# A change to a kernel

A Trainium2 kernel in raw Bass. Each change is traced through the code before it is run; then its result is given, and at the end why.

## The inputs

From the reference program:

~~~python
kernel_name = 'mk_prb_d1_jaxref_r8_83dc16'
~~~

The reference program's inputs, by name, type and shape:

~~~text
L0_attn_hidden_states: float32 [4, 1024, 256]
L0_attn_w_q: float32 [256, 256]
L0_attn_w_k: float32 [256, 256]
L0_attn_w_v: float32 [256, 256]
L0_attn_w_o: float32 [256, 256]
L0_attn_eg_w1: float32 [64, 256]
L0_attn_eg_b1: float32 [64]
L0_attn_eg_w2: float32 [1, 64]
L0_attn_eg_b2: float32 [1]
L0_attn_memory_gate: float32 [16]
L0_attn_fine_memories: float32 [4, 16, 16, 16]
L0_attn_fine_memory_norms: float32 [4, 16, 16]
L0_ffn_gate_weight: float32 [8, 256]
L0_ffn_w_gate: float32 [8, 176, 256]
L0_ffn_w_up: float32 [8, 176, 256]
L0_ffn_w_down: float32 [8, 256, 176]
L0_ffn_sw_gate: float32 [352, 256]
L0_ffn_sw_up: float32 [352, 256]
L0_ffn_sw_down: float32 [256, 352]
~~~

## The kernel

This version passes the check below. Parts that the changes do not touch are left out, as marked.

~~~python
import numpy as np
import concourse.bass as bass
from concourse import mybir
from collections import Counter
from contextlib import ExitStack
F32 = mybir.dt.float32
F32R = mybir.dt.float32r
BF16 = mybir.dt.bfloat16
I32 = mybir.dt.int32
ALU = mybir.AluOpType
ACT = mybir.ActivationFunctionType
AX = mybir.AxisListType
P = 128
B, SEQ, H = 4, 1024, 256
T = B * SEQ
NTA = T // P
NT = SEQ // P
NS = 2
ST = SEQ // NS
TS = ST // P
KC = H // P
NH, HD, NM = 16, 16, 4
HH = NH // KC
HE = HD + 1
# ... lines 25 to 31 left out
EPS = 1e-6
LN_EPS = 1e-5
NP = NH // 2
PP = NP // KC
MV = NM * (HD + 1) + HE
CF = NM * 2 * HD
CC = CF + 2 * HD
WN = CC + 2 * (NM + 1)
# ... lines 40 to 49 left out
W_PIECE = WUP // B
D_PIECE = E * 2 * H // B
def places(nc, scope):
    def sb(name, shape, dt=F32):
        return scope.enter_context(nc.sbuf_tensor(name, shape, dt))
# ... lines 55 to 63 left out
def chain(eng, done, before=0):
    links = [0]
    def link(ins):
        links[0] += 1
        ins.then_inc(done, 1)
        eng.wait_ge(done, before + links[0])
    return link, links
def since(eng, signal, count):
    if count > 0:
        eng.wait_ge(signal, count)
# ... lines 74 to 76 left out
def tokens_phase(nc, d, c, w):
    with ExitStack() as scope:
        sb, bank, sem = places(nc, scope)
# ... lines 80 to 89 left out
        stage_w, stage_d = c["mem_rows"][:, 0:W_PIECE], c["mem_rows"][:, 0:D_PIECE]
# ... lines 91 to 135 left out
        s_stw, s_std, s_tick, s_tail, s_tailed, s_neg = (
            sem("t_stw"), sem("t_std"), sem("t_tick"), sem("t_tail"), sem("t_tailed"), sem("t_neg"))
        s_ident, s_first = sem("t_ident"), [sem(f"t_first{h}") for h in range(NS)]
        s_x = [[sem(f"t_x{u}{h}") for h in range(NS)] for u in range(2)]
        s_sc = [sem(f"t_sc{u}") for u in range(2)]
        s_bst, s_hst, s_ready = c["s_bst"], c["s_hst"], sem("t_ready")
        s_st, s_mv, s_rstd, s_xn = sem("t_st"), sem("t_mv"), sem("t_rstd"), sem("t_xn")
# ... lines 143 to 149 left out
        s_wh, s_wl, s_dve, s_pool = sem("t_wh"), sem("t_wl"), sem("t_dve"), sem("t_pool")
        s_qk, s_elu, s_sum = sem("t_qk"), sem("t_elu"), sem("t_sum")
        s_v, s_vout, s_vst = sem("t_v"), sem("t_vout"), sem("t_vst")
# ... lines 153 to 170 left out
        def _(sp):
            def half(h):
                return slice(h * TS, (h + 1) * TS)
            def tokens(b, signals):
                for h in range(NS):
                    since(sp, s_bst[h], 16 * (b - 1))
                    sp.dma_start(x_in[b % 2][:, half(h), :], x_tok[b, :, half(h), :]).then_inc(signals[h], 16)
# ... lines 178 to 183 left out
            def store_base(b, s):
                sp.wait_ge(s_base, b * 2 * NS + 2 * (s + 1))
                sp.dma_start(base_d[b * NS + s, :, :, :], x_in[b % 2][:, half(s), :]).then_inc(s_bst[s], 16)
            def stage_down(b):
                to = stage_d.rearrange("p (e f n) -> p e f n", f=2, n=H)
                source = d["wd_all"][:, b * D_PIECE:(b + 1) * D_PIECE].rearrange("p (e f n) -> p e f n", f=2, n=H)
                head = P - FC
                sp.dma_start(to[0:FC, :, 0, :], source[:, :, 0, :]).then_inc(s_std, 16)
                sp.dma_start(to[FC:P, :, 0, :], source[0:head, :, 1, :]).then_inc(s_std, 16)
                sp.dma_start(to[0:FT, :, 1, :], source[head:FC, :, 1, :]).then_inc(s_std, 16)
                sp.dma_start(to[FD:FD + FT, :, 1, :], source[head:FC, :, 1, :]).then_inc(s_std, 16)
# ... lines 195 to 198 left out
            def store_values(b, s):
                sp.wait_ge(s_vout, 2 * NS * b + 2 * (s + 1))
                sp.dma_start(d["v"][b, :, half(s), :, :], v_half[:, :, :, :]).then_inc(s_vst, 16)
# ... lines 202 to 208 left out
            tokens(1, s_x[1])
            for b in range(B):
                since(sp, s_wl, 2 * b)
                sp.dma_start(stage_w, d["w_up"][:, b * W_PIECE:(b + 1) * W_PIECE]).then_inc(s_stw, 16)
                if b:
                    store_base(b - 1, 1)
                if b and b + 1 < B:
                    tokens(b + 1, s_x[(b + 1) % 2])
                store_values(b, 0)
                sp.wait_ge(s_wl, 2 * b + 1)
                stage_down(b)
# ... lines 220 to 228 stand in the diff
            sp.wait_ge(s_tailed, 16 * E)
            sp.wait_ge(s_ready, 1)
            for j in range(UNROLL):
                at = sp.value_load(c["start"][0:1, j:j + 1], min_val=0, max_val=E * REGION - P)
                sp.dma_start(c["xg"][j], d["rows"][bass.ds(at, P), :]).then_inc(c["s_ga"][j], 16)
            store_base(B - 1, 1)
# ... lines 235 to 237 left out
        def _(pe):
            pe.wait_ge(s_ident, 16)
            def rows_T(b, s):
                pe.wait_ge(s_xn, b * NT + (s + 1) * TS)
                for kc in range(KC):
                    if s:
                        pe.wait_ge(s_xl, b * NS * KC + kc + 1)
# ... lines 245 to 247 left out
                    for j in range(TS):
                        mm = pe.transpose(ps_a[kc][:, j * P:(j + 1) * P],
                                          xn[b % 2][:, s * TS + j, kc * P:(kc + 1) * P], c["ident"][:, :])
                    mm.then_inc(s_xT, 1)
            def hidden(b, k):
                s, f = STEPS[k]
                sup = slice(s * ST, (s + 1) * ST)
# ... lines 255 to 259 left out
                for kc in range(KC):
                    mm = three(pe, ps_g[k % 2][0:rows, :],
                               [sg[i][:, kc, f * P:f * P + rows] for i in range(2)],
                               [xT[i][:, kc, sup] for i in range(2)], kc == 0, kc == KC - 1)
# ... lines 264 to 266 left out
                for kc in range(KC):
                    mm = three(pe, ps_u[k % 2][0:rows, :],
                               [su[i][:, kc, f * P:f * P + rows] for i in range(2)],
                               [xT[i][:, kc, sup] for i in range(2)], kc == 0, kc == KC - 1)
                mm.then_inc(s_u, 1)
            def values(b, s, pair):
# ... lines 273 to 283 left out
                mm.then_inc(s_v, 1)
# ... lines 285 to 332 left out
            for b in range(B):
# ... lines 334 to 337 left out
                if b == 0:
                    pe.wait_ge(s_ones, 1)
                    for m in range(KC):
                        mm = pe.matmul(ps_y[1][:, 0:NM], c["before"][:, :], c["norms"][:, m, :],
# ... lines 342 to 366 left out
        def _(act):
            act.dma_start(*c["loads"][0]).then_inc(s_ident, 16)
            for to, source in c["loads"][1:]:
                act.dma_start(to, source).then_inc(c["s_load"], 16)
            def shared_high(n):
# ... lines 372 to 378 stand in the diff
                for t in range(h * TS, (h + 1) * TS):
                    act.activation(xn[b % 2][:, t, :], x_in[b % 2][:, t, :], ACT.Identity,
                                   bias=shift[:, t:t + 1], scale=rstd[:, t:t + 1]).then_inc(s_xn, 1)
            def xT_high(b, s):
                for kc in range(KC):
                    act.wait_ge(s_xT, b * NS * KC + s * KC + kc + 1)
                    act.activation(xT[0][:, kc, s * ST:(s + 1) * ST], ps_a[kc][:, :],
                                   ACT.Copy).then_inc(s_xh, 1)
            def silu_of(b, k):
# ... lines 388 to 393 left out
                if f == 2:
                    ins = act.activation(silu[SF[2]:SF[2] + E, s, :],
                                         ps_g[k % 2][SF[2]:SF[2] + E, :], ACT.Copy)
                ins.then_inc(s_silu, 1)
            def high(b, k):
# ... lines 399 to 401 left out
                act.activation(hT[0][0:SF[f], HSLOT[s, f], :], silu[0:SF[f], k % 2, :], ACT.Copy).then_inc(s_hh, 1)
            def logits_out(b, s):
                act.wait_ge(s_lgT, b * NS + s + 1)
                since(act, s_slot, b)
                act.activation(logit[:, s * TS:(s + 1) * TS, :],
                               ps_a[s][:, 0:TS * E].rearrange("p (t e) -> p t e", e=E),
                               ACT.Copy).then_inc(s_lg, 1)
            def values_out(b, s, pair):
                act.wait_ge(s_v, 2 * NS * b + 2 * s + pair + 1)
                since(act, s_vst, 16 * (NS * b + s))
                act.activation(v_half[:, 2 * pair:2 * pair + 2, :, 0:HD], ps_y[pair][:, :]
                               .rearrange("p (t h e) -> p t h e", t=2, e=HD), ACT.Copy).then_inc(s_vout, 1)
# ... lines 414 to 428 left out
            for b in range(B):
                xT_high(b, 1)
                if b == 0:
                    act.wait_ge(s_wq, 16)
                    act.activation(w["wqkv"][0][:, :], st_q, ACT.Copy).then_inc(s_wqh, 1)
# ... lines 434 to 447 left out
                act.wait_ge(s_stw, 16 * (b + 1))
                act.activation(w["wb"][0][:, b * W_PIECE:(b + 1) * W_PIECE], stage_w, ACT.Copy).then_inc(s_wh, 1)
                values_out(b, 1, 0)
# ... lines 451 to 460 stand in the diff
                elu(b, 1)
                high(b, 5)
                for i in range(2, NQ):
# ... lines 464 to 473 left out
        def _(dve):
# ... lines 475 to 478 left out
            dve.memset(v_half[:, :, :, HD:HE], 1.0)
            dve.memset(neg[:, :], -1.0)
            dve.memset(half_neg[:, :], -0.5).then_inc(s_neg, 1)
            def norm_stats(b, tiles, n):
                for t in tiles:
                    ins = dve.bn_stats(stats[:, t, :], x_in[b % 2][:, t, :])
                ins.then_inc(s_st, 1)
                dve.wait_ge(s_st, n + 1)
                dve.memset(tick, 0.0)
# ... lines 488 to 498 stand in the diff
                dve.tensor_tensor(parts[1], st, parts[0].bitcast(F32), ALU.subtract).then_inc(s_swl, 1)
            def xT_low(b, s):
                for kc in range(KC):
                    sup = slice(s * ST, (s + 1) * ST)
                    dve.wait_ge(s_xh, b * NS * KC + s * KC + kc + 1)
                    dve.tensor_tensor(xT[1][:, kc, sup], ps_a[kc][:, :],
                                      xT[0][:, kc, sup].bitcast(F32), ALU.subtract).then_inc(s_xl, 1)
            def constants():
                dve.wait_ge(c["s_load"], (c["n_load"] - 1) * 16)
                dve.tensor_scalar(c["region"][:, :], c["region"][:, :], float(REGION) / T, None, ALU.mult)
                dve.tensor_reduce(c["parity"][:, :], c["same_head"][:, :].rearrange("p (g r) -> p r g", r=2),
                                  AX.X, ALU.add)
                dve.tensor_copy(before_bf[:, :], c["before"][:, :]).then_inc(s_pro, 1)
# ... lines 512 to 529 left out
            def table_blocks():
                def per_block(x):
                    return x.unsqueeze(1).broadcast_to([P, NI, x.shape[1]])
                dve.wait_ge(s_sc[0], B // 2 * SCATTERED)
                table(dve.tensor_tensor(ge[:, :, :], blk[:, :].unsqueeze(2).broadcast_to([P, NI, E]),
                                       per_block(first[:, 0:E]), ALU.is_ge))
                dve.tensor_tensor(tmp[:, :, 0:E - 1], ge[:, :, 1:E], per_block(count_f[:, 0:E - 1]), ALU.mult)
                table(dve.tensor_reduce(blk_e[:, :], ge[:, :, :], AX.X, ALU.add))
                table(dve.tensor_reduce(blk_first[:, :], tmp[:, :, 0:E - 1], AX.X, ALU.add))
                table(dve.scalar_tensor_tensor(start[:, :], blk_e[:, :], float(REGION // P), blk[:, :],
                                              ALU.mult, ALU.add))
                table(dve.tensor_tensor(start[:, :], start[:, :], blk_first[:, :], ALU.subtract))
                table(dve.tensor_scalar(start[:, :], start[:, :], -float(REGION // P), float(P), ALU.add, ALU.mult))
                dve.tensor_copy(c["start"][:, :], start[:, :]).then_inc(s_ready, 1)
            def table_words():
                table(dve.memset(e_f[:, 0:2], 0.0))
                table(dve.tensor_scalar(e_f[:, 2:NI + 2], blk_e[:, :], -1.0, None, ALU.add))
                passes = NI // UNROLL
                digit = [e_f[:, j:j + (passes - 1) * UNROLL + 1:UNROLL] for j in range(UNROLL + 2)]
                table(dve.tensor_copy(pack[:, :], digit[UNROLL + 1]))
                for j in reversed(range(UNROLL + 1)):
                    table(dve.scalar_tensor_tensor(pack[:, :], pack[:, :], float(E), digit[j], ALU.mult, ALU.add))
                table(dve.tensor_copy(c["pack"][:, :], pack[:, :]))
            def token_shifts():
                table(dve.scalar_tensor_tensor(c["run"][:, :], first[:, 0:E], float(P), c["region"][:, :],
                                              ALU.mult, ALU.subtract))
                table(dve.tensor_scalar(c["run"][:, :], c["run"][:, :], float(2 * P), None, ALU.add))
# ... lines 557 to 574 left out
            def sums(b, i):
                s, what, j = PROJ[i]
                to = halves[:, half_slot(b, s, what)[0], j, :]
# ... lines 578 to 581 left out
                else:
                    dve.scalar_tensor_tensor(to, to, 1.0, ps_proj[i % 4][:, :], ALU.min, ALU.add).then_inc(s_sum, 1)
# ... lines 584 to 611 left out
            def slots(b):
# ... lines 613 to 615 left out
                link(dve.tensor_tensor(pos[:, :, :], ps_a[0][:, 0:NT * E]
                                       .rearrange("p (t e) -> p t e", e=E),
                                       c["run"][:, :].unsqueeze(1).broadcast_to([P, NT, E]), ALU.add))
                dve.tensor_tensor(c["run"][:, :], ps_a[0][:, NT * E:(NT + 1) * E], c["run"][:, :],
                                  ALU.add).then_inc(s_pos, 1)
                link(dve.tensor_tensor(pos[:, :, :], pos[:, :, :],
                                       c["region"][:, :].unsqueeze(1).broadcast_to([P, NT, E]), ALU.add))
                dve.tensor_tensor(r_b[:, :, :], picks[0], pos[:, :, :], ALU.mult)
                link(dve.tensor_tensor(r_c[:, :, :], picks[1], pos[:, :, :], ALU.mult))
                dve.tensor_reduce(slot_f[:, 0, :], r_b[:, :, :], AX.X, ALU.add)
                link(dve.tensor_reduce(slot_f[:, 1, :], r_c[:, :, :], AX.X, ALU.add))
# ... lines 627 to 629 left out
            for h in range(NS):
                dve.wait_ge(s_first[h], 16)
                norm_stats(0, range(h * TS, (h + 1) * TS), h)
# ... lines 633 to 635 left out
            for b in range(B):
# ... lines 637 to 643 left out
                if b == 0:
                    dve.wait_ge(s_nsum, 1)
                    table(dve.tensor_copy(c["nsum"][:, 0:NM], ps_y[1][:, 0:NM]))
                    table(dve.tensor_reduce(c["nsum"][:, NM:NM + 1], c["nsum"][:, 0:NM], AX.X, ALU.add))
                    dve.tensor_scalar(c["alive"][:, :], c["nsum"][:, :], EPS, None, ALU.is_ge)
# ... lines 649 to 652 left out
                low(b, 0)
                first_choice(b)
                rows_of(b, 2)
# ... lines 656 to 673 stand in the diff
                at = slice(b * D_PIECE, (b + 1) * D_PIECE)
                dve.tensor_tensor(w["wd"][1][:, at], stage_d, w["wd"][0][:, at].bitcast(F32),
# ... lines 676 to 681 stand in the diff
                sums(b, 1)
                low(b, 5)
                for i in range(2, NQ):
                    sums(b, i)
                    if b + 1 == B and i == 5:
                        residual(b, 0)
# ... lines 688 to 697 stand in the diff
            link, _ = chain(pool, s_pool)
            def scale_and_shift(tiles, n):
                pool.wait_ge(s_mv, n + 1)
                link(pool.tensor_tensor(rstd[:, tiles], meanvar[:, tiles, 1], ln_eps[:, tiles], ALU.add))
# ... lines 702 to 721 stand in the diff
                        pool.indirect_dma_start(
                            d["rows"], bass.IndirectOffsetOnAxis(ap=slot_i[u][:, k, t:t + 1], axis=0),
                            xn[u][:, t, :], None).then_inc(s_sc[u], 16)
def experts_phase(nc, d, c, w):
    with ExitStack() as scope:
        sb, bank, sem = places(nc, scope)
# ... lines 728 to 749 left out
        total_w = c["mem_rows"][:, NP * WN:NP * WN + NTA]
        block = scope.enter_context(nc.Block(no_gpsimd_drain=True))
        @block.sync
        def _(sp):
# ... lines 754 to 757 left out
            fetch(slice(UNROLL, UNROLL + 1), 0)
# ... lines 759 to 826 left out
        def _(act):
            def high_tokens(q):
                act.activation(xb[q][0][:, :, :], ps_x[q][:, 0:H].rearrange("p (k n) -> p k n", k=KC),
                               ACT.Copy).then_inc(s_xh, 1)
# ... lines 831 to 834 left out
            def blocks(it):
                for u in range(UNROLL):
# ... lines 837 to 844 left out
                    act.activation(hb[o][:, :, :], ps_h[o][:, 0:2 * P].rearrange("p (k n) -> p k n", k=2),
                                   ACT.Copy).then_inc(s_hh, 1)
# ... lines 847 to 892 left out
        def _(pool):
            for signal, count in start_at:
                pool.sem_inc(signal, count)
            for signal in s_yst:
                pool.sem_inc(signal, 16)
# ... lines 898 to 923 left out
            for q in range(PP):
                for r in range(2):
                    rows = slice((2 * q + r) * HD, (2 * q + r + 1) * HD)
                    for at, n, name in ((0, NM * HD, "mem"), (NM * HD, NM, "mem_norms")):
                        source = d[name].rearrange("p (g n) -> p g n", g=NP)[64 * r:64 * r + HD, q:NP:PP, :]
                        pool.dma_start(raw[rows, :, at:at + n], source).then_inc(s_mem, 16)
            fine, norms_ = raw[:, :, 0:NM * HD], raw[:, :, NM * HD:NM * (HD + 1)]
            coarse_m, coarse_n = raw[:, :, NM * (HD + 1):MV - 1], raw[:, :, MV - 1:MV]
            pool.wait_ge(s_mem, 16 * 2 * 2 * PP)
# ... lines 933 to 942 left out
            for r in range(2):
                to = [(of_fine[:, :, n, r, :], slice(n * HD, (n + 1) * HD)) for n in range(NM)]
# ... lines 945 to 960 left out
            for i, (to, source, signal) in enumerate(ahead):
                pool.wait_ge(s_xT, 24 + 8 * i)
                pool.dma_start(to, source).then_inc(signal, 16)
def attention_order():
    order = [("mask", 0, 0, r) for r in range(2)] + [("norms", 0, 0, j) for j in range(NB3)]
    tiles = [(b, t) for b in range(B) for t in range(NT)]
    for i, (b, t) in enumerate(tiles):
# ... lines 968 to 993 left out
        order.append(("local", b, t, 0))
# ... lines 995 to 1000 left out
    last = B - 1
    order += [("rows", last, NT - 1, 0), ("outT", last, NT - 2, 0), ("rest", last, NT - 1, 0),
              ("oproj", last, NT - 2, 0), ("outT", last, NT - 1, 0), ("oproj", last, NT - 1, 0)]
# ... lines 1004 to 1009 stand in the diff
NO_BANK = ("weights", "qmean", "mexp", "mask", "fine", "rest", "rows", "fold", "state", "coef")
RING = [x for x in ATT_ORDER if x[0] not in NO_BANK]
TURN = {use: n for n, use in enumerate(RING)}
def attention_phase(nc, d, c, w):
    with ExitStack() as scope:
        sb, bank_, sem = places(nc, scope)
        sqT, skT, v_of, alive = c["sqT"], c["skT"], c["v1"], c["alive"]
        halves = c["halves"][:, :, :, :].rearrange("p i k n -> p (i k n)")
        sq_of = [sqT[:, :, :], halves[:, 0:KC * SEQ].rearrange("p (k n) -> p k n", k=KC)]
        causal, s_causal = sb("causal_s", [P, CH]), sem("a_causal")
        masked = [sb(f"masked{r}", [P, KC, SEQ]) for r in range(2)]
        keep, gate = c["keep"], sb("gate_s", [P, NH])
        half_b2 = sb("half_b2", [P, 1])
# ... lines 1023 to 1029 stand in the diff
        probs = sb("probs", [P, PP, 4, CH])
        k_tok = sb("k_tok", [P, H])
        state = [sb(f"state{h}", [P, KC, HH * HE]) for h in range(3)]
        den = sb("den", [P, NH])
        rn_of = [sb(f"rn{q}", [P, NP, NM + 1, 2]) for q in range(2)]
        local, coarseT = c["mem_rows"][:, NM * H:(NM + 1) * H], sb("coarseT", [P, KC, P])
        coarse_of = [sb(f"coarse{q}", [P, H]) for q in range(2)]
        hid, e_t = sb("hid", [G1, P]), sb("e_t", [P, 2])
        coef, coef_c = sb("coef", [P, NP, NM, 2]), sb("coef_c", [P, NH])
        rest = sb("rest", [P, H])
        prod_of = [x.rearrange("p (g n e) -> p g n e", g=NP, n=NM)
                   for x in (c["mem_rows"][:, 0:NM * H], sb("prod2", [P, NM * H])[:, :])]
        att = sb("att", [P, H])
        attT = [sb(f"attT{q}", [P, KC, P]) for q in range(2)]
        yg = [sb(f"yg{i}", [P, TOP, H]) for i in range(GATHERS)]
        tick_a = sb("tick_a", [P, 1])
        total = sb("total", [P, NT, H])
        ring = [bank_(f"a_ring{i}") for i in range(NR)]
        sums = bank_("a_sums")
        s_pdve = sem("a_pdve")
        s_dve, s_pool = sem("a_dve"), sem("a_pool")
        s_tick, s_qtot = sem("a_tick"), sem("a_qtot")
        s_ga = [sem(f"a_ga{i}") for i in range(GATHERS)]
        s_q, s_k, s_v = c["s_q"], c["s_k"], c["s_v"]
        def queries_there(eng, b):
            if b == 0:
                eng.wait_ge(c["s_q0"], 16 * KC)
            else:
                eng.wait_ge(s_q[b % 2], 16 * KC * ((b + 1) // 2))
# ... lines 1059 to 1063 left out
        def values_there(eng, b):
            if b == 0:
                eng.wait_ge(c["s_v0"], 16 * NS)
            else:
                eng.wait_ge(s_v[b % 2], 16 * NS * ((b + 1) // 2))
        s_bx, s_out = ([sem(f"a_{n}{s}") for s in range(NS)] for n in ("bx", "out"))
        s_yc, s_ysum, s_sum = sem("a_yc"), sem("a_ysum"), sem("a_sum")
        ready = {name: sem(f"a_ps_{name}") for name in
                 ("mean", "norms", "keys", "scores", "outT", "coarseT",
                  "hidden", "values", "local", "gate", "state", "oproj")}
        s_valT = sem("a_valT")
        s_mask = sem("a_mask")
        s_with = sem("a_with")
# ... lines 1077 to 1082 left out
        stage_times = {
            "mean": 1, "norms": NB3 * NT, "keys": NT, "scores": 4 * NT, "outT": NT, "coarseT": NT, "hidden": NT,
            "values": 2 * NT, "local": NT, "gate": NT, "state": STATES, "oproj": NT}
        last_reader = {
            "mean": s_mean, "norms": s_with,
            "keys": s_ktok, "scores": s_probs, "outT": s_attT, "coarseT": s_coarseT, "hidden": s_hid,
            "values": s_valT, "local": s_local, "gate": s_e, "oproj": s_sum}
# ... lines 1090 to 1102 left out
        out_v = d["out"].rearrange("(b s t p) c -> b s p t c", s=NS, t=TS, p=P)
        block = scope.enter_context(nc.Block(no_gpsimd_drain=True))
        @block.sync
        def _(sp):
            def half(s):
                return slice(s * TS, (s + 1) * TS)
            def load_base(b, s):
                since(sp, s_out[s], 16 * b)
                sp.dma_start(total[:, half(s), :], base_src[b, :, half(s), :]).then_inc(s_bx[s], 16)
            def store(b, s):
                since(sp, s_sum, b * NT + (s + 1) * TS)
                sp.dma_start(out_v[b, s, :, :, :], total[:, half(s), :]).then_inc(s_out[s], 16)
            def load_keys(b, s):
                sup = slice(s * ST, (s + 1) * ST)
                since(sp, ready["keys"], (b - 1) * NT + (s + 1) * TS)
# ... lines 1118 to 1128 stand in the diff
            load_base(0, 0)
            for b in range(B):
                if b:
# ... lines 1132 to 1140 left out
            for tiles in (slice(TS, NT - 1), slice(NT - 1, NT)):
                since(sp, s_sum, (B - 1) * NT + tiles.stop)
                sp.dma_start(out_v[B - 1, 1, :, tiles.start - TS:tiles.stop - TS, :], total[:, tiles, :]
# ... lines 1144 to 1147 left out
        def _(pe):
            def walk(items):
                for item in items:
# ... lines 1151 to 1154 left out
                    tok = slice(t * P, (t + 1) * P)
                    if what in ("scores", "norms", "values") and j:
                        continue
                    ps = use_bank(pe, item) if what != "state" else sums
                    if what == "mean":
                        since(pe, s_qmean, 1)
                        for i in range(B):
                            for m in range(KC):
                                at = (i * KC + m) * NM * HH
                                mm = pe.matmul(ps[:, at:at + NM * HH], qmean[:, i * KC + m, :],
                                               norm_bd[:, m, :, :, :], start=True, stop=True)
                    elif what == "norms":
                        if t == 0:
                            queries_there(pe, b)
                        to = [ps] + [use_bank(pe, (what, b, n, i)) for i in range(1, NB3)]
                        for m in range(KC):
                            for q in range(PP):
# ... lines 1172 to 1174 left out
                                if m == KC - 1:
                                    mm.then_inc(ready["norms"], 1)
# ... lines 1177 to 1182 left out
                    elif what == "scores":
                        since(pe, s_mask, b * NS * 2 + (t // TS + 1) * 2)
                        to = [ps] + [use_bank(pe, (what, b, n, i)) for i in range(1, PP)]
                        for i in range(4):
                            for h in range(2):
                                of = slice(t * P + h * CH, t * P + (h + 1) * CH)
                                for q in range(PP):
# ... lines 1190 to 1193 left out
                                    if i == 3 and h:
                                        mm.then_inc(ready["scores"], 1)
# ... lines 1196 to 1215 left out
                    elif what == "values":
                        to = [ps, use_bank(pe, (what, b, n, 1))]
                        for n_done, g in enumerate((0, 2, 1, 3)):
                            if n_done % 2 == 0:
                                since(pe, s_probs, b * NT * 4 + t * 4 + n_done + 2)
                            for h in range(2):
# ... lines 1222 to 1226 left out
                                if g == 3:
                                    mm.then_inc(ready["values"], 1)
# ... lines 1229 to 1253 left out
                    elif what == "state":
# ... lines 1255 to 1264 left out
                        else:
                            for m in range(KC):
                                for q in range(PP):
                                    at = m * P + 32 * q
                                    first = m * HH + 2 * q
                                    mm = pe.matmul(ps[32 * q:32 * (q + 1), first * HE:(first + 2) * HE],
                                                   k_tok[of, at:at + 32], v_of[of, b % 2, t, first:first + 2, :],
                                                   start=False, stop=True, skip_group_check=True)
                    mm.then_inc(ready[what], 1)
            walk(ATT_ORDER)
        @block.scalar
        def _(act):
            def walk(items):
                for item in items:
                    what, b, n, j = item
                    t = n
                    if what == "mask":
                        keys_there(act, b, n)
                        since(act, ready["scores"], (b - 1) * 4 * NT + (n + 1) * 4 * TS)
                        half = slice(n * ST, (n + 1) * ST)
                        act.activation(masked[j][:, :, half], skT[:, :, half], ACT.Copy,
# ... lines 1286 to 1294 left out
                    if what == "rows":
# ... lines 1296 to 1298 left out
                        for k in range(TOP):
                            ins = act.activation(rows[:, k, :], rows[:, k, :], ACT.Copy,
                                                 scale=c["cw"][:, k, tile:tile + 1])
                        ins.then_inc(s_yc, 1)
                        continue
                    ps = bank((what, b, n, j))
# ... lines 1305 to 1311 stand in the diff
                        since(act, ready["state"], b * STATES + 2 * t)
                        act.activation(k_tok[:, :], ps[:, 0:H], ACT.Copy).then_inc(s_ktok, 1)
                    elif what == "outT":
                        since(act, ready["oproj"], b * NT + t - 1)
                        act.activation(attT[t % 2][:, :, :], ps[:, 0:H].rearrange("p (k n) -> p k n", k=KC),
                                       ACT.Copy).then_inc(s_attT, 1)
                    elif what == "coarseT":
                        since(act, ready["hidden"], b * NT + t)
                        act.activation(coarseT[:, :, :], ps[:, 0:H].rearrange("p (k n) -> p k n", k=KC),
                                       ACT.Copy).then_inc(s_coarseT, 1)
                    elif what == "hidden":
                        since(act, ready["gate"], b * NT + t)
                        act.activation(hid[:, :], ps[0:G1, 0:P], ACT.Relu, bias=c["b1"][:, 0:1]).then_inc(s_hid, 1)
                    elif what == "values":
                        since(act, ready["local"], b * NT + t)
                        act.activation(valT[:, :, j * CH:(j + 1) * CH], ps[:, 0:4 * CH].rearrange("p (g n) -> p g n", g=4),
                                       ACT.Copy).then_inc(s_valT, 1)
                    elif what == "gate":
                        since(act, s_rest, b * NT + t)
                        act.activation(e_t[:, 0:1], ps[:, 0:1], ACT.Tanh,
                                       bias=half_b2[:, 0:1], scale=0.5).then_inc(s_e, 1)
            walk(ATT_ORDER)
# ... lines 1334 to 1339 stand in the diff
            link(dve.tensor_scalar(keep[:, :], gate[:, :], -1.0, 1.0, ALU.mult, ALU.add))
            link(dve.tensor_scalar(keep[:, :], keep[:, :], 1e-30, None, ALU.max))
            link(dve.reciprocal(over_keep[:, :], keep[:, :]))
            link(dve.tensor_scalar(half_gate[:, :], gate[:, :], 0.5, None, ALU.mult))
            for m in range(KC):
                for i in range(NM):
                    dve.tensor_tensor(norm_bd[:, m, :, i, :],
                                      c["same_head"][:, :].rearrange("p (g r) -> p g r", r=2),
                                      c["norms"][:, m, i:i + 1].unsqueeze(2).broadcast_to([P, PP, 2]), ALU.mult)
            def walk(items):
                link, _ = chain(dve, s_dve)
                for item in items:
# ... lines 1352 to 1356 left out
                    rn, coarse = rn_of[t % 2], coarse_of[t % 2]
# ... lines 1358 to 1365 left out
                    elif what == "mean":
# ... lines 1367 to 1369 left out
                        since(dve, ready["mean"], 1)
                        dve.tensor_copy(mw[:, :, :, :, :].rearrange("p b g n r -> p (b g n r)"),
                                        ps[:, 0:B * KC * NM * HH]).then_inc(s_mean, 1)
                        since(dve, s_mean, 1)
                        link(dve.tensor_reduce(both_m[0], by_memory, AX.X, ALU.max))
                        dve.tensor_tensor(all_m, all_m, both_m[0].unsqueeze(2).broadcast_to([P, B * NP, NM, 2]),
                                          ALU.subtract).then_inc(s_mx, 1)
                    elif what == "weights":
                        since(dve, s_mexp, 1)
                        link(dve.tensor_reduce(both_m[0], by_memory, AX.X, ALU.add))
                        link(dve.reciprocal(both_m[1], both_m[0]))
                        link(dve.tensor_tensor(mw_m[:, 0, :, :, :], mw_m[:, 1, :, :, :],
                                               half_gate[:, :].rearrange("p (g r) -> p g r", r=2).unsqueeze(1)
                                               .broadcast_to([P, B, NP, 2]), ALU.mult))
                        link(dve.tensor_tensor(all_m, all_m, both_m[0].unsqueeze(2).broadcast_to([P, B * NP, NM, 2]),
                                               ALU.mult))
                        link(dve.tensor_tensor(all_m, all_m, alive[:, 0:NM].unsqueeze(1).unsqueeze(3)
                                               .broadcast_to([P, B * NP, NM, 2]), ALU.mult))
                    elif what == "norms":
                        if j < NB3 - 1:
# ... lines 1390 to 1397 stand in the diff
                        dve.tensor_tensor(coarse[:, :].rearrange("p (g r e) -> p g r e", r=2, e=HD),
                                          both[:, :, CF:CC].rearrange("p g (r e) -> p g r e", e=HD),
                                          rn[:, :, NM, :].unsqueeze(3).broadcast_to([P, NP, 2, HD]),
                                          ALU.mult).then_inc(s_coarse, 1)
                    elif what == "scores":
                        if (b, t, j) == (0, 0, 0):
                            dve.wait_ge(s_causal, 32)
                        since(dve, ready["scores"], b * 4 * NT + 4 * t + j + 1)
                        since(dve, ready["values"], b * 2 * NT + 2 * t)
                        dve.tensor_tensor(probs[:, j, :, :], ps[:, 0:4 * CH].rearrange("p (h i) -> p h i", i=CH),
                                          causal[:, :].unsqueeze(1).broadcast_to([P, 4, CH]),
                                          ALU.mult).then_inc(s_probs, 1)
                    elif what == "local":
                        heads = ps[:, :].rearrange("p (h e) -> p h e", e=VC)
                        since(dve, ready["local"], b * NT + t + 1)
                        link(dve.scalar_tensor_tensor(den[:, :], heads[:, :, HD], EPS, over_keep[:, :],
                                                      ALU.max, ALU.mult))
                        link(dve.reciprocal(den[:, :], den[:, :]))
                        dve.tensor_tensor(local[:, :].rearrange("p (h e) -> p h e", e=HD), heads[:, :, 0:HD],
                                          den[:, :].unsqueeze(2).broadcast_to([P, NH, HD]),
                                          ALU.mult).then_inc(s_local, 1)
                    elif what == "coef":
# ... lines 1420 to 1423 left out
                        link(dve.scalar_tensor_tensor(coef[:, :, :, :].rearrange("p g n r -> p g (n r)"),
                                                      rn[:, :, 0:NM, :].rearrange("p g n r -> p g (n r)"),
                                                      e_t[:, 1:2], mw[:, b, :, :, :].rearrange("p g n r -> p g (n r)"),
                                                      ALU.mult, ALU.mult))
                    elif what == "rest":
                        since(dve, s_att, b * NT + t)
                        link(dve.tensor_tensor(rest[:, :].rearrange("p (h e) -> p h e", e=HD),
                                               coarse[:, :].rearrange("p (h e) -> p h e", e=HD),
                                               coef_c[:, :].unsqueeze(2).broadcast_to([P, NH, HD]), ALU.mult))
                        since(dve, s_local, b * NT + t + 1)
                        dve.tensor_tensor(rest[:, :], local[:, :], rest[:, :], ALU.subtract).then_inc(s_rest, 1)
                    elif what == "fold":
                        since(dve, ready["state"], b * STATES + 2 * t + j + 1)
                        since(dve, ready["local"], b * NT + t)
                        dve.tensor_tensor(state[(2 * t + j + 1) % 3][:, :, :].rearrange("p k (h e) -> p k h e", e=HE),
                                          sums[:, 0:KC * HH * HE].rearrange("p (k h e) -> p k h e", k=KC, e=HE),
                                          c["same_head"][:, :].unsqueeze(1).unsqueeze(3)
                                          .broadcast_to([P, KC, HH, HE]), ALU.mult).then_inc(s_state, 1)
                    elif what == "fine":
# ... lines 1443 to 1445 left out
                        half = slice(j * PP, (j + 1) * PP)
                        dve.tensor_tensor(prod[:, half, :, :].rearrange("p g n (r e) -> p g (n r) e", e=HD),
                                          with_mem[(b * NT + t) % 3][:, half, 0:CF].rearrange("p g (m e) -> p g m e", e=HD),
                                          coef[:, half, :, :].rearrange("p g n r -> p g (n r)").unsqueeze(3)
                                          .broadcast_to([P, PP, NM * 2, HD]), ALU.mult).then_inc(s_prod, 1)
# ... lines 1451 to 1456 left out
        def _(pool):
            def walk(items):
# ... lines 1459 to 1470 left out
                for what, b, t, j in items:
                    if what == "rows":
                        pool.wait_ge(s_bx[t // TS], (b + 1) * 16)
# ... lines 1474 to 1493 left out
def build(nc, d):
    d["rows"] = nc.dram_tensor("d_rows", (E * REGION, H), F32, kind="Internal").ap()
    for what in "qk":
# ... lines 1497 to 1500 left out
    with ExitStack() as scope:
        sb, _, sem = places(nc, scope)
# ... lines 1503 to 1521 left out
        c["s_q"], c["s_k"], c["s_v"] = ([sem(f"c_{n}{i}") for i in range(2)] for n in "qkv")
# ... lines 1523 to 1536 left out
            w["wd"] = [sb(f"wd{i}", [P, E * 2 * H], F32R) for i in range(2)]
# ... lines 1538 to 1593 left out
~~~

## The check

Each version is built for the chip and then run in the instruction-level simulator with its race detector on. The run must end, and the outputs must be finite and agree with the reference within bounds. A version can fail by a data race, a semaphore race, a deadlock, NaN or inf, wrong values, a read of memory that it has not written, or a refusal by the build. The simulator fills memory that was never written with NaN and refuses most reads of bytes that still belong to an earlier tile. The race detector takes semaphore waits and drains, with what follows from them, as order. Queue order serves between TensorE's matmuls and transposes, except in the row-tile case below; on another engine it does not order a compute instruction's write after an earlier compute instruction's read, whatever the distance. It also counts as data races, when nothing orders them, two engines on one PSUM bank and 32-partition quadrant, reads included; two matmuls from different row tiles of one tiling mode into one bank and quadrant; and two Pool instructions in which different Q7 cores both read or both write the same 16 partitions, the cores being counted from each operand's start partition. A wait on an engine's compute instruction covers its earlier compute instructions. Most reads of SBUF or PSUM bytes last written under another tensor's name are refused, padding included.

## Change 1, to the kernel above

~~~diff
--- before.py
+++ after.py
@@ -220,9 +220,12 @@
                 store_values(b, 1)
                 if b == B - 1:
                     tails()
-                store_base(b, 0)
+                if b + 1 < B:
+                    store_base(b, 0)
                 for s in range(NS):
                     for what in "qk":
+                        if (s, what) == (1, "k") and b + 1 == B:
+                            store_base(b, 0)
                         store_half(b, s, what)
             for u in range(2):
                 sp.wait_ge(s_sc[u], B // 2 * SCATTERED)
@@ -372,7 +375,7 @@
                 st, parts = shared[n]
                 act.activation(parts[0], st, ACT.Copy).then_inc(s_swh, 1)
             def normed(b, h):
-                act.wait_ge(s_rstd, b * NS + h + 1)
+                act.wait_ge(s_rstd, b + 2 if b else h + 1)
                 if b == 1:
                     act.wait_ge(s_swl, 2)
                 since(act, s_sc[b % 2], SCATTERED * (b // 2))
@@ -451,10 +454,10 @@
                 high(b, 3)
                 values_out(b, 1, 1)
                 silu_of(b, 4)
+                act.wait_ge(s_std, 64 * (b + 1))
+                act.activation(w["wd"][0][:, b * D_PIECE:(b + 1) * D_PIECE], stage_d, ACT.Copy).then_inc(s_wh, 1)
                 if b + 1 < B:
                     normed(b + 1, 0)
-                act.wait_ge(s_std, 64 * (b + 1))
-                act.activation(w["wd"][0][:, b * D_PIECE:(b + 1) * D_PIECE], stage_d, ACT.Copy).then_inc(s_wh, 1)
                 silu_of(b, 5)
                 high(b, 4)
                 elu(b, 0)
@@ -488,11 +491,11 @@
                 for t in tiles:
                     ins = dve.bn_aggr(meanvar[:, t, :], stats[:, t, :])
                 ins.then_inc(s_mv, 1)
-            def next_stats(b, h):
-                dve.wait_ge(s_x[b % 2][h], 16 * ((b + 1) // 2))
-                if h == 0:
-                    dve.wait_ge(s_xn, b * NT)
-                norm_stats(b, range(h * TS, (h + 1) * TS), b * NS + h)
+            def next_stats(b):
+                for h in range(NS):
+                    dve.wait_ge(s_x[b % 2][h], 16 * ((b + 1) // 2))
+                dve.wait_ge(s_xn, b * NT)
+                norm_stats(b, range(NT), b + 1)
             def shared_low(n):
                 st, parts = shared[n]
                 dve.wait_ge(s_swh, n + 1)
@@ -656,18 +659,16 @@
                 low(b, 1)
                 second_choice(b)
                 rows_of(b, 3)
-                if b + 1 < B:
-                    next_stats(b + 1, 0)
                 slots(b)
                 low(b, 2)
-                if b + 1 < B:
-                    next_stats(b + 1, 1)
                 dve.wait_ge(s_wh, 2 * b + 1)
                 at = slice(b * W_PIECE, (b + 1) * W_PIECE)
                 dve.tensor_tensor(w["wb"][1][:, at], stage_w, w["wb"][0][:, at].bitcast(F32),
                                   ALU.subtract).then_inc(s_wl, 1)
                 low(b, 3)
-                if b + 1 == B:
+                if b + 1 < B:
+                    next_stats(b + 1)
+                else:
                     table_counts()
                 rows_of(b, 4)
                 dve.wait_ge(s_wh, 2 * b + 2)
@@ -676,6 +677,8 @@
                                   ALU.subtract).then_inc(s_wl, 1)
                 if b + 1 < B:
                     residual(b, 0)
+                else:
+                    table_blocks()
                 rows_of(b, 5)
                 low(b, 4)
                 sums(b, 0)
@@ -688,10 +691,9 @@
                 if b + 1 < B:
                     xT_low(b + 1, 0)
                 else:
-                    table_blocks()
+                    table_words()
+                    token_shifts()
                 residual(b, 1)
-            table_words()
-            token_shifts()
         @block.gpsimd
         def _(pool):
             pool.wait_ge(s_neg, 1)
@@ -702,20 +704,18 @@
                 link(pool.tensor_tensor(rstd[:, tiles], rstd[:, tiles], half_neg[:, tiles], ALU.pow))
                 link(pool.tensor_tensor(shift[:, tiles], meanvar[:, tiles, 0], neg[:, tiles], ALU.mult))
                 pool.tensor_tensor(shift[:, tiles], shift[:, tiles], rstd[:, tiles], ALU.mult).then_inc(s_rstd, 1)
-            def both_halves(b):
-                for h in range(NS):
-                    scale_and_shift(slice(h * TS, (h + 1) * TS), b * NS + h)
-            both_halves(0)
+            for h in range(NS):
+                scale_and_shift(slice(h * TS, (h + 1) * TS), h)
             for b in range(B):
                 u = b % 2
-                if b + 1 < B:
-                    both_halves(b + 1)
                 pool.wait_ge(s_slot, b + 1)
                 pool.wait_ge(c["s_load"], (c["n_load"] - 1) * 16)
                 since(pool, s_tick, b)
                 pool.tensor_tensor(tick_p, c["lane"][:, :], c["lane"][:, :],
                                    ALU.add).then_inc(s_tick, 1)
                 for t in range(NT):
+                    if t == TS - 1 and b + 1 < B:
+                        scale_and_shift(slice(0, NT), b + 2)
                     if t == TS:
                         pool.wait_ge(s_sc[u], SCATTERED * (b // 2) + SCATTERED // 2)
                     for k in range(TOP):
@@ -1004,6 +1004,7 @@
     return order
 ATT_ORDER = attention_order()
 NR = 7
+NR2 = 2 * (NM + 1)
 CH = P // 2
 STATES = 2 * NT - 1
 GATHERS = 3
@@ -1023,7 +1024,7 @@
         over_keep, half_gate = sb("over_keep", [P, NH]), sb("half_gate", [P, NH])
         ones = c["before"]
         valT = sb("valT", [P, 4, P])
-        with_mem = [sb(f"with_mem{q}", [P, NP, WN]) for q in range(3)]
+        with_mem = [sb(f"with_mem{q}", [P, NP, WN + NR2]) for q in range(3)]
         norm_bd = sb("norm_bd", [P, KC, PP, NM, 2])
         qsum, qtot, qmean = c["qsum"], sb("qtot", [P, B, KC]), sb("qmean", [P, B * KC, P])
         mw, mw_m = sb("mw", [P, B, NP, NM, 2]), sb("mw_m", [P, 2, B, NP, 2])
@@ -1118,11 +1119,11 @@
                 since(sp, s_mask, (b - 1) * NS * 2 + (s + 1) * 2)
                 sp.dma_start(skT[:, :, sup], d["k"][b, :, :, sup]).then_inc(s_k[s], 16)
             def load_ahead(b):
-                since(sp, ready["local"], (b - 1) * NT)
-                for kc in range(KC):
-                    sp.dma_start(sq_of[b % 2][:, kc, :], d["q"][b, :, kc, :]).then_inc(s_q[b % 2], 16)
-                for s in range(NS):
-                    sp.dma_start(v_of[:, b % 2, half(s), :, :], d["v"][b, :, half(s), :, :]).then_inc(s_v[b % 2], 16)
+                pieces = [(sq_of[b % 2][:, kc, :], d["q"][b, :, kc, :], s_q[b % 2]) for kc in range(KC)]
+                pieces += [(v_of[:, b % 2, half(s), :, :], d["v"][b, :, half(s), :, :], s_v[b % 2]) for s in range(NS)]
+                for i, (to, source, signal) in enumerate(pieces):
+                    since(sp, ready["local"], (b - 1) * NT + 1 + i)
+                    sp.dma_start(to, source).then_inc(signal, 16)
             for h in range(2):
                 of = slice(h * CH, (h + 1) * CH)
                 sp.dma_start(causal[of, :], d["causal"][of, of]).then_inc(s_causal, 16)
@@ -1305,7 +1306,7 @@
                     since(act, ready[what], b * stage_times[what] + nth(what, n, j))
                     if what == "norms":
                         since(act, s_prod, b * KC * NT + KC * (t - 2))
-                        act.activation(with_mem[(b * NT + t) % 3][:, j:NP:PP, :],
+                        act.activation(with_mem[(b * NT + t) % 3][:, j:NP:PP, 0:WN],
                                        ps[:, 0:KC * WN].rearrange("p (m w) -> p m w", m=KC),
                                        ACT.Copy).then_inc(s_with, 1)
                     elif what == "keys":
@@ -1334,6 +1335,8 @@
         @block.vector
         def _(dve):
             link, links = chain(dve, s_pdve)
+            for x in with_mem:
+                link(dve.memset(x[:, :, WN:], EPS))
             link(dve.tensor_scalar(half_b2[:, :], c["b2"][:, :], 0.5, None, ALU.mult))
             link(dve.tensor_scalar(den[:, :], keep[:, :], 1.0, None, ALU.add))
             link(dve.reciprocal(gate[:, :], den[:, :]))
@@ -1390,8 +1393,9 @@
                             continue
                         since(dve, s_with, b * NB3 * NT + NB3 * (t + 1))
                         both = with_mem[(b * NT + t) % 3]
-                        link(dve.tensor_scalar(rn[:, :, :, :].rearrange("p g n r -> p g (n r)"),
-                                               both[:, :, CC:], EPS, None, ALU.max))
+                        link(dve.tensor_reduce(rn[:, :, :, :].rearrange("p g n r -> p g (n r)"),
+                                               both[:, :, CC:].rearrange("p g (two m) -> p g m two", two=2),
+                                               AX.X, ALU.max))
                         link(dve.reciprocal(rn[:, :, :, :], rn[:, :, :, :]))
                         since(dve, ready["coarseT"], b * NT + t - 1)
                         since(dve, s_rest, b * NT + t - 1)
~~~

### Trace

1. Hunks in order.
- SP end of loop: `store_base(b, 0)` for the last batch moves behind three `store_half` calls (`s_base`, `s_bst[0]`).
- ACT `normed`: the `s_rstd` threshold becomes `b + 2 if b else h + 1`.
- ACT: the `stage_d` copy (`s_std`, `s_wh`) moves ahead of `normed(b + 1, 0)`.
- DVE `next_stats`: one call covers all 8 tiles (`s_x`, `s_xn`, `s_st`, `s_mv`, `stats`, `meanvar`).
- DVE loop: `next_stats(b + 1)` sits after `low(b, 3)`; `table_blocks` moves earlier, and `table_words` and `token_shifts` go before `residual(b, 1)`.
- Pool: `scale_and_shift` for the next batch runs inside the scatter loop at `t == TS - 1`.
- Attention: `NR2 = 10`; `with_mem` is widened; ACT writes `0:WN`; DVE memsets the tail; the `max` becomes a `tensor_reduce`; `load_ahead` gets one wait per piece.

2. Counts. Batch 0 calls `norm_stats` with n = 0, 1, so `s_st` and `s_mv` reach 2. Batch 1 uses n = 2 and reaches 3; batch 3 uses n = 4 and reaches 5. Pool at loop b calls `scale_and_shift(slice(0, NT), b + 2)`, which waits `s_mv >= b + 3`: 3 at b = 0, 5 at b = 2. `s_rstd` is 2 after batch 0, then 3, 4, 5. `normed(1, h)` waits 3 and `normed(3, h)` waits 5. Both halves of a later batch share one increment, which covers all 8 columns. The counts match.

3. Can the new `meanvar`, `stats`, `rstd` and `shift` overwrite values still in use? `dve.wait_ge(s_xn, b * NT)` stands before `norm_stats`; for b = 1 it needs 8, meaning every batch-0 `normed` activation. Those waited on `s_rstd`, hence on Pool's reads of `meanvar`, hence on `bn_aggr` reading `stats`. Pool rewrites `rstd` only after `s_mv`, which follows that wait. The old h == 1 call borrowed the wait from h == 0; the merged call carries it before all eight tiles. Both `s_x` waits precede `bn_stats`, so the loaded tokens are covered too.

4. Does the move build a cycle? For b = 0, ACT reaches `normed(1, 0)` after `high(0, 3)`, `silu_of(0, 4)` and the wd copy. It needs `s_rstd` 3, so Pool past `s_slot` 1 and `s_mv` 3, so DVE past `slots(0)`, `low(0, 2)`, the wb subtraction, `low(0, 3)` and `next_stats(1)`. `low(0, 3)` uses `high(0, 3)`, ahead on ACT. The wb subtraction waits `s_wh >= 1`, also ahead. The wd copy waits `s_std` 64, from `stage_down(0)` after `s_wl >= 1`, which DVE gives before `low(0, 3)`. Nothing DVE prints before `next_stats` uses silu 5 or high 4.

5. The PE order behind `slots` is unprinted. Before the change, `slots(b)` stood ahead of `low(b, 2)` and the wb subtraction on DVE, while the ACT wd copy needed that subtraction through `stage_down`. Since the old `normed(b + 1, 0)` came before the wd copy, PE's slot matmuls could have leaned on that activation only by program position: PE would have to wait for batch b+1 rows or for silu 5. `hidden(b, 5)` needs bank `k % 2 = 1` from step 3, which is earlier. No printed line ties slots to a later ACT step.

6. Middle trip b = 1: `next_stats(2)` needs `s_x[0][h] >= 16`. SP issues `tokens(2, ...)` in loop 1 after `store_base(0, 1)`, which needs `residual(0, 1)` from DVE's loop 0. That is done before DVE enters loop 1. `normed(2, 0)` waits `s_sc[0] >= SCATTERED`, from Pool's batch 0, issued before Pool's loop 1. Pool blocked at t = 3 holds back only batch 1's later scatters, which nothing before `next_stats(2)` reads on printed lines.

7. Last trip b = 3: Pool skips the call by `b + 1 < B`. DVE `table_blocks` waits `s_sc[0] >= 2 * SCATTERED`, i.e. batches 0 and 2. Pool's batch 2 is released at t = 3 by `next_stats(3)` in DVE's loop 2, so it completes. `first` and `count_f` come from `table_counts`, earlier in the same trip. `blk_e` and `blk_first` are linked before `table_words` reads them. Which buffers `ge`, `tmp` and `e_f` overlay is left out.

8. Could the earlier `s_ready` let SP gather into `c["xg"]` too soon? SP still passes all four `store_half` calls, the `s_sc` waits and `s_tailed` before `s_ready`. The old signal followed all sums; now the last `store_half` supplies that, though its `s_sum` line is left out. The moved `store_base(3, 0)` needs `residual(3, 0)`, run by DVE at `i == 5`; SP waits there after three half stores and DVE does not wait on it in printed lines.

9. Pool between DMAs: four linked `tensor_tensor` operations, the last signalling `s_rstd`. The slices start at partition 0, so every Q7 core works on its own 16 partitions. `link` puts a semaphore wait between dependent steps, and `xn[u]` is not touched.

10. `with_mem`: the last axis is WN + 10, and CC = WN − 10, so `CC:` has 20 words, split as two rows of 10. The view `p g m two` is [128, NP, 10, 2] with three free dims; the reduce output is [128, NP, 10], matching `rn`. ACT writes `0:WN` of rows `j:NP:PP`; `s_with` covers them. The tail holds EPS from `link(dve.memset(x[:, :, WN:], EPS))`, written under the same name by the same engine, with a completed wait. The bytes differ from ACT's, so neither write meets the other, and no later printed line rewrites the tail. max(norm, EPS) equals the old value, in fp32 SBUF on VectorE, a legal reduction along the free axis.

11. Do three more `s_pdve` increments disturb a wait? `chain` counts its own links, so DVE agrees with itself. No printed wait on `s_pdve` from another engine exists. Growth is 3 × 8 × 10 × 4 = 960 bytes per partition; the total cannot be formed.

12. `load_ahead`: KC + NS = 4 pieces wait for local counts (b−1)·8 + 1 to + 4. For b = 1 that is 1, 2, 3, 4; for b = 3, 17 to 20. Each wait is later than the old one, so buffer reuse is only safer. `s_q` still gains 32 and `s_v` 32 per batch. Could SP block on local tile 4 while that tile needs a load queued behind it? Tiles 0 to 3 need the first key half; the call order in SP's loop is left out, so this stays the open liveness point.

13. Weighing: no printed line gives a fault. The riskiest new access is Pool's whole-batch rewrite of `rstd` and `shift`, closed by `dve.wait_ge(s_xn, b * NT)` ahead of `s_mv`. Remaining doubt is SP blocking in `load_ahead`, the unseen overlays of the table buffers, and 960 bytes of space. The forecast is a pass.

Verdict before the run: it passes the check (chance of passing: 77 in 100).

### Result

The version passed the check. It also gave the right result on a Trainium2 chip.

## Why change 1 passed

A near version failed with a data race:

~~~text
PsumBankConflict: PSUM bank conflict (core 0): PE WRITE(a_sums) and the earlier DVE READ(a_sums) both use PSUM bank 7, partitions 0-31, and nothing orders them: the earlier instruction is DVE instruction #808 and engine PE is only synchronized with DVE instructions through #807.
Prior Instruction I-13406 : DVE TensorTensor wait:S[a_with]>=8 out=[dt.float32@rn1_set:[[80, 128], [1, 80]]] in=[dt.float32@with_mem1_set+160:[[1360, 128], [170, 8], [1, 10]], dt.float32@a_sums_set+272:[[512, 128], [0, 8], [0, 10]]] op=AluOpType.max  update:S[a_dve]++1
[cut]
~~~

From that version to this one (the hunks that bear on the fault; one other is left out):

~~~diff
--- before.py
+++ after.py
@@ -1024,5 +1025,5 @@
         ones = c["before"]
         valT = sb("valT", [P, 4, P])
-        with_mem = [sb(f"with_mem{q}", [P, NP, WN]) for q in range(3)]
+        with_mem = [sb(f"with_mem{q}", [P, NP, WN + NR2]) for q in range(3)]
         norm_bd = sb("norm_bd", [P, KC, PP, NM, 2])
         qsum, qtot, qmean = c["qsum"], sb("qtot", [P, B, KC]), sb("qmean", [P, B * KC, P])
@@ -1047,5 +1048,4 @@
         ring = [bank_(f"a_ring{i}") for i in range(NR)]
         sums = bank_("a_sums")
-        floor = sums[:, KC * HH * HE:KC * HH * HE + 1].broadcast_to([P, NP])
         s_pdve = sem("a_pdve")
         s_dve, s_pool = sem("a_dve"), sem("a_pool")
@@ -1307,5 +1307,5 @@
                     if what == "norms":
                         since(act, s_prod, b * KC * NT + KC * (t - 2))
-                        act.activation(with_mem[(b * NT + t) % 3][:, j:NP:PP, :],
+                        act.activation(with_mem[(b * NT + t) % 3][:, j:NP:PP, 0:WN],
                                        ps[:, 0:KC * WN].rearrange("p (m w) -> p m w", m=KC),
                                        ACT.Copy).then_inc(s_with, 1)
@@ -1336,5 +1336,6 @@
         def _(dve):
             link, links = chain(dve, s_pdve)
-            dve.memset(sums[:, KC * HH * HE:KC * HH * HE + 1], EPS)
+            for x in with_mem:
+                link(dve.memset(x[:, :, WN:], EPS))
             link(dve.tensor_scalar(half_b2[:, :], c["b2"][:, :], 0.5, None, ALU.mult))
             link(dve.tensor_scalar(den[:, :], keep[:, :], 1.0, None, ALU.add))
@@ -1393,6 +1394,7 @@
                         since(dve, s_with, b * NB3 * NT + NB3 * (t + 1))
                         both = with_mem[(b * NT + t) % 3]
-                        link(dve.tensor_tensor(rn[:, :, :, :].rearrange("p g n r -> p g (n r)"), both[:, :, CC:],
-                                               floor.unsqueeze(2).broadcast_to([P, NP, 2 * (NM + 1)]), ALU.max))
+                        link(dve.tensor_reduce(rn[:, :, :, :].rearrange("p g n r -> p g (n r)"),
+                                               both[:, :, CC:].rearrange("p g (two m) -> p g m two", two=2),
+                                               AX.X, ALU.max))
                         link(dve.reciprocal(rn[:, :, :, :], rn[:, :, :, :]))
                         since(dve, ready["coarseT"], b * NT + t - 1)
~~~

The easiest place to break was the floor under the norms. It now lies in SBUF: `dve.memset(x[:, :, WN:], EPS)` fills the tail of `with_mem`. ACT writes only `0:WN`, and `dve.tensor_reduce(...)` reads 20 words per row as ten pairs, with no PSUM operand.

The near version kept EPS in `sums[:, KC * HH * HE:KC * HH * HE + 1]`, word 272 of `a_sums`, bank 7. Its norms step read that word through `floor` in a `tensor_tensor` with `ALU.max`. The message shows this DVE read at `a_sums_set+272`, with `with_mem1_set+160` and `rn1`, which is tile 1.

PE also writes `sums` for "state", in columns below 272. The message orders PE only behind DVE #807, and the floor read is #808. The message names no writing instruction; it is likely a state matmul, whose waits are left out.

The rule comes from the check's text and the message: two engines on one PSUM bank and quadrant need an order, reads included. The Trainium skill's PSUM page agrees, and says disjoint columns of the bank collide as well. This version removes that DVE read. "fold" still reads `sums`, and its `s_state` increment is printed; the PE wait on it is not.

The version is also right on the chip; the near version's chip run is not shown.

The trace in hindsight. The forecast was right. Step 10 decided it: it followed EPS into the SBUF tail, kept ACT's bytes apart and checked the shape of the reduction. Step 13 ranked Pool's rewrite of `rstd` and `shift` as riskiest; the near run shows the floor's home was where this change had broken.

Step 7, "`blk_e` and `blk_first` are linked before `table_words` reads them": `table_words` reads only `blk_e`; `blk_first` is read inside `table_blocks`.

Step 9, "four linked `tensor_tensor` operations": three are inside `link`; the fourth carries `then_inc(s_rstd, 1)`.

Steps 5, 7, 8, 11 and 12 rested in part on left-out lines: the overlays are step 7's doubt, the space step 11's. The pass settles their doubts for this program: no deadlock in `load_ahead`, no harmful overlay, and 960 more bytes fit.

To carry over. When a constant is parked in spare columns of a PSUM bank that TensorE keeps writing, check that every VectorE read of it is ordered against those writes by bank and quadrant, not by columns; an SBUF home for the constant takes that read off the bank.
